# QKV projection moved from fp32 to three split float32r matmuls, with the SBUF overlays, zero fills and semaphores rearranged to make room

A Trainium2 kernel in raw Bass, reviewed for correctness before it was run.

## The reference

~~~python
import numpy as np
import jax
import jax.numpy as jnp
def _softmax(x, axis=-1):
    return jax.nn.softmax(x, axis=axis)
def _gelu(x):
    return jax.nn.gelu(x, approximate=True)
def _silu(x):
    return jax.nn.silu(x)
def _sigmoid(x):
    return jax.nn.sigmoid(x)
def _layernorm(x, axis=-1, eps=1e-05):
    m = jnp.mean(x, axis=axis, keepdims=True)
    v = jnp.var(x, axis=axis, keepdims=True)
    return (x - m) / jnp.sqrt(v + eps)
def _scatter_add(tgt, idx, src, axis=0):
    return tgt.at[idx].add(src)
def _segment_sum(src, seg, n):
    return jax.ops.segment_sum(src, seg, n)
kernel_name = 'mk_sandwich_d1_jaxref_r8_cbb9bd'
def setup_inputs(seed: int=0):
    np.random.seed(seed)
    _w = jnp.asarray
    def _L0_attn_setup():
        import jax, jax.numpy as jnp
        import numpy as np
        B, S, E, H = (2, 256, 512, 32)
        D = E // H
        ROPE_BASE = 10000.0
        MASK_VAL = -66504.0
        def _rope(x, cos, sin):
            x1, x2 = jnp.split(x, 2, axis=-1)
            return jnp.concatenate([x1 * cos - x2 * sin, x2 * cos + x1 * sin], axis=-1)
        key = jax.random.key(seed)
        k1, k2, k3, k4, k5 = jax.random.split(key, 5)
        return {'hidden_states': jax.random.normal(k1, (B, S, E), dtype=jnp.float32), 'qkv_w': jax.random.normal(k2, (E, 3 * E), dtype=jnp.float32) * 0.02, 'qkv_b': jax.random.normal(k3, (3 * E,), dtype=jnp.float32) * 0.02, 'out_w': jax.random.normal(k4, (E, E), dtype=jnp.float32) * 0.02, 'out_b': jax.random.normal(k5, (E,), dtype=jnp.float32) * 0.02}
    _L0_attn_in = _L0_attn_setup()
    def _L0_ffn_setup():
        import jax, jax.numpy as jnp
        import numpy as np
        H = 512
        I = 256
        E = 16
        TOPK = 4
        SI = 256
        key = jax.random.key(seed)
        ks = jax.random.split(key, 9)
        s = 0.02
        return {'hidden_states': jax.random.normal(ks[0], (2, 256, H), dtype=jnp.float32), 'gate_w': jax.random.normal(ks[1], (E, H), dtype=jnp.float32) * s, 'bias': jnp.zeros((E,), dtype=jnp.float32), 'Wg': jax.random.normal(ks[2], (E, I, H), dtype=jnp.float32) * s, 'Wu': jax.random.normal(ks[3], (E, I, H), dtype=jnp.float32) * s, 'Wd': jax.random.normal(ks[4], (E, H, I), dtype=jnp.float32) * s, 'Sg': jax.random.normal(ks[5], (SI, H), dtype=jnp.float32) * s, 'Su': jax.random.normal(ks[6], (SI, H), dtype=jnp.float32) * s, 'Sd': jax.random.normal(ks[7], (H, SI), dtype=jnp.float32) * s}
    _L0_ffn_in = _L0_ffn_setup()
    _d = {'L0_attn_hidden_states': _L0_attn_in['hidden_states'], 'L0_attn_qkv_w': _L0_attn_in['qkv_w'], 'L0_attn_qkv_b': _L0_attn_in['qkv_b'], 'L0_attn_out_w': _L0_attn_in['out_w'], 'L0_attn_out_b': _L0_attn_in['out_b'], 'L0_ffn_gate_w': _L0_ffn_in['gate_w'], 'L0_ffn_bias': _L0_ffn_in['bias'], 'L0_ffn_Wg': _L0_ffn_in['Wg'], 'L0_ffn_Wu': _L0_ffn_in['Wu'], 'L0_ffn_Wd': _L0_ffn_in['Wd'], 'L0_ffn_Sg': _L0_ffn_in['Sg'], 'L0_ffn_Su': _L0_ffn_in['Su'], 'L0_ffn_Sd': _L0_ffn_in['Sd']}
    _x0 = _d['L0_attn_hidden_states']
    _d['L0_attn_hidden_states'] = jax.random.normal(jax.random.fold_in(jax.random.key(seed), 1), (2, 512, 512), dtype=_x0.dtype)
    del _x0
    return _d
def reference(L0_attn_hidden_states, L0_attn_qkv_w, L0_attn_qkv_b, L0_attn_out_w, L0_attn_out_b, L0_ffn_gate_w, L0_ffn_bias, L0_ffn_Wg, L0_ffn_Wu, L0_ffn_Wd, L0_ffn_Sg, L0_ffn_Su, L0_ffn_Sd):
    def _L0_attn_ref(hidden_states, qkv_w, qkv_b, out_w, out_b):
        import jax, jax.numpy as jnp
        import numpy as np
        B, S, E, H = (2, 256, 512, 32)
        D = E // H
        ROPE_BASE = 10000.0
        MASK_VAL = -66504.0
        def _rope(x, cos, sin):
            x1, x2 = jnp.split(x, 2, axis=-1)
            return jnp.concatenate([x1 * cos - x2 * sin, x2 * cos + x1 * sin], axis=-1)
        b, s, e = hidden_states.shape
        qkv = hidden_states @ qkv_w + qkv_b
        q, k, v = jnp.split(qkv, 3, axis=-1)
        q = q.reshape(b, s, H, D)
        k = k.reshape(b, s, H, D)
        v = v.reshape(b, s, H, D)
        half = D // 2
        inv_freq = 1.0 / ROPE_BASE ** (jnp.arange(0, half, dtype=jnp.float32) / half)
        ang = jnp.arange(s, dtype=jnp.float32)[:, None] * inv_freq[None, :]
        cos = jnp.cos(ang)[None, :, None, :]
        sin = jnp.sin(ang)[None, :, None, :]
        q = _rope(q, cos, sin)
        k = _rope(k, cos, sin)
        scale = 1.0 / jnp.sqrt(jnp.asarray(D, dtype=hidden_states.dtype))
        scores = jnp.einsum('bqhd,bkhd->bhqk', q, k) * scale
        causal = jnp.tril(jnp.ones((s, s), dtype=scores.dtype))
        scores = scores + (1.0 - causal) * MASK_VAL
        probs = jax.nn.softmax(scores, axis=-1)
        ctx = jnp.einsum('bhqk,bkhd->bqhd', probs, v).reshape(b, s, e)
        return ctx @ out_w + out_b
    def _L0_ffn_ref(hidden_states, gate_w, bias, Wg, Wu, Wd, Sg, Su, Sd):
        import jax, jax.numpy as jnp
        import numpy as np
        H = 512
        I = 256
        E = 16
        TOPK = 4
        SI = 256
        orig_shape = hidden_states.shape
        x = hidden_states.reshape(-1, orig_shape[-1])
        scores = jax.nn.sigmoid(x @ gate_w.T) + bias
        topk_w, topk_idx = jax.lax.top_k(scores, TOPK)
        topk_w = topk_w / (jnp.sum(topk_w, axis=-1, keepdims=True) + 1e-20)
        cw = jnp.sum(jax.nn.one_hot(topk_idx, E, dtype=x.dtype) * topk_w[..., None], axis=1)
        g = jnp.einsum('th,eih->eti', x, Wg)
        u = jnp.einsum('th,eih->eti', x, Wu)
        z = jax.nn.silu(g) * u
        zw = z * cw.T[:, :, None]
        out = jnp.einsum('eti,ehi->th', zw, Wd)
        out = out + jax.nn.silu(x @ Sg.T) * (x @ Su.T) @ Sd.T
        return out.reshape(orig_shape)
    x = L0_attn_hidden_states
    x = x + _layernorm(_L0_attn_ref(_layernorm(x, axis=-1), L0_attn_qkv_w, L0_attn_qkv_b, L0_attn_out_w, L0_attn_out_b), axis=-1)
    x = x + _layernorm(_L0_ffn_ref(_layernorm(x, axis=-1), L0_ffn_gate_w, L0_ffn_bias, L0_ffn_Wg, L0_ffn_Wu, L0_ffn_Wd, L0_ffn_Sg, L0_ffn_Su, L0_ffn_Sd), axis=-1)
    return x
_drawn_inputs = setup_inputs
def setup_inputs(seed=0):
    import zlib
    import numpy as np
    out = dict(_drawn_inputs(seed))
    spreads = {'L0_ffn_bias': (0.0, 0.1)}
    factors = {}
    for name, (base, spread) in spreads.items():
        noise = np.random.default_rng([zlib.crc32(name.encode()), seed]).standard_normal(out[name].shape)
        drawn = base * np.exp(spread * noise) if base else spread * noise
        out[name] = jnp.asarray(drawn.astype(out[name].dtype))
    for name, factor in factors.items():
        out[name] = (out[name] * factor).astype(out[name].dtype)
    return out
~~~

## The kernel before

This version passed the check below.

Parts that the change does not touch are left out, as marked.

~~~python
from contextlib import ExitStack
import concourse.bass as bass
from concourse import mybir
F32 = mybir.dt.float32
F32R = mybir.dt.float32r
BF16 = mybir.dt.bfloat16
I32 = mybir.dt.int32
U32 = mybir.dt.uint32
ALU = mybir.AluOpType
ACT = mybir.ActivationFunctionType
AX = mybir.AxisListType
P = 128
B, S, E = 2, 512, 512
H, D = 32, 16
T = B * S
NT = T // P
TB = S // P
KE = E // P
NP = B * H // 2
STK = 64
NX, TOPK, FI = 16, 4, 256
KF = FI // P
MAXT = T * TOPK // P + NX - 1
TT = MAXT + 3
EPS = 1e-5
MASKED_BITS = 0xC782
ONE_BITS = 0x3F80
WSLOT = 3 * KE * FI
RING = 4
def build(nc, x, qkv_w, qkv_b, out_w, out_b, gate, ebias, wg, sg, sd,
          ident, mask, tri, rope, tok, less, steps, out):
    ctx = ExitStack()
    with ctx:
        def sb(name, shape, dt=F32):
            return ctx.enter_context(nc.sbuf_tensor(name, shape, dt))
        def sem(name):
            return ctx.enter_context(nc.semaphore(name))
        bank = [ctx.enter_context(nc.psum_tensor(f"bank{i}", [P, 512], F32)) for i in range(8)]
        ident_sb = sb("ident_sb", [P, P])
        identb = sb("identb", [P, P], BF16)
        mask_sb = sb("mask_sb", [P, P], BF16)
        rope_sb = sb("rope_sb", [P, TB, 4, D])
        outb_sb = sb("outb_sb", [P, E])
        x_sb = sb("x_sb", [P, NT, E])
        stats = sb("stats", [P, NT, 6])
        mv = sb("mv", [P, NT, 2])
        rstd = sb("rstd", [P, NT])
        shift = sb("shift", [P, NT])
        nwt = sb("nwt", [P, 2, NT])
        work = sb("work", [P, 10240])
        qkvw_sb = work[:, 0:6144].rearrange("p (k n) -> p k n", k=KE)
        xn = work[:, 6144:7168].rearrange("p (r e) -> p r e", r=2)
        xT = work[:, 7168:8192].rearrange("p (r k q) -> p r k q", r=2, k=KE)
        qkraw = work[:, 8192:10240].rearrange("p (r f h d) -> p r f h d", r=2, f=2, h=H)
        probs = work[:].rearrange("p (r u c q) -> p r u c q", r=2, u=2, c=5)
        outw_sb = sb("outw_sb", [P, KE, E])
        rot = sb("rot", [P, 2, H, D])
        big = sb("big", [P, 16384])
        qkr = big[:, 0:8192].rearrange("p (b f u t c) -> p b f u t c", b=B, f=2, u=H // 2, t=TB)
        vaug = big[:, 8192:16384].rearrange("p (t h d) -> p t h d", t=NT, h=H)
        mneg = sb("mneg", [P, 2, 8], F32R)
        mT = sb("mT", [8, 2, P])
        rsum = sb("rsum", [P, TB, 4])
        cx = sb("cx", [P, NT, E])
        s_const = sem("const_loaded")
        s_xin = [sem(f"x_loaded{b}") for b in range(B)]
        s_w = [sem(f"{f}_weights_loaded") for f in "qkv"]
        s_idl = sem("identity_loaded")
        s_ow = sem("out_weights_loaded")
        s_idb = sem("identity_in_bf16")
        s_init = sem("buffers_initialised")
        dch = sem("vector_chain")
        pch = sem("pool_chain")
        s_xn = sem("xn_ready")
        s_xtr = sem("x_transposed")
        s_xT = sem("xT_ready")
        s_qkv = sem("qkv_done")
        s_raw = sem("qkv_evacuated")
        s_rot = sem("rope_sin_part_ready")
        s_rope = sem("rope_done")
        s_st = sem("stacks_ready")
        s_hi = sem("stacks_high_parts_ready")
        s_trq = sem("q_stacks_transposed")
        s_tr = sem("k_stacks_transposed")
        s_qe = sem("q_evacuated")
        s_kf = sem("k_evacuated")
        s_mx = sem("max_scores_done")
        s_red = sem("max_reduced")
# ... lines 89 to 97 left out
        s_cx = sem("ctx_normalised")
        hT = work[:, 0:4096].rearrange("p (k t) -> p k t", k=KE)
        ctxT = work[:, 4096:5120].rearrange("p (r k q) -> p r k q", r=2, k=KE)
        sgu_sb = work[:, 5120:7168].rearrange("p (k n) -> p k n", k=KE)
        sd_sb = work[:, 7168:8192].rearrange("p (k n) -> p k n", k=KF)
        zs = work[:, 8192:10240].rearrange("p (k t) -> p k t", k=KF)
        ring = big[:, 0:RING * WSLOT]
        above = big[:, 12288:14336].rearrange("p (t e f) -> p t e f", t=NT, e=NX)
        equal = big[:, 14336:16384].rearrange("p (t e f) -> p t e f", t=NT, e=NX)
        gate_sb = sb("gate_sb", [P, KE, NX])
        ebias_sb = sb("ebias_sb", [P, NX])
        less_sb = sb("less_sb", [P, NX, NX])
# ... lines 110 to 125 left out
        sl_f = sb("sl_f", [P, NT, TOPK])
        sl_i = sb("sl_i", [P, 2, NT, TOPK], U32)
        sl_at = sb("sl_at", [P, 2, NT, TOPK])
        empty = sb("empty", [P, TT])
# ... lines 130 to 132 left out
        table = sb("table", [P, TT, 2], I32)
        gidx = sb("gidx", [P, 2], U32)
        smeta = sb("smeta", [P, 2, 2], I32)
        loop = big[:, 12288:16384]
        hg = loop[:, 0:1024].rearrange("p (r e) -> p r e", r=2)
        hTt = loop[:, 1024:2048].rearrange("p (r k q) -> p r k q", r=2, k=KE)
        th = loop[:, 2048:2560].rearrange("p (r f) -> p r f", r=2)
        act_z = loop[:, 2560:3072].rearrange("p (r f) -> p r f", r=2)
        z = loop[:, 3072:3584].rearrange("p (r f) -> p r f", r=2)
        zT = loop[:, 3584:4096].rearrange("p (r k q) -> p r k q", r=2, k=KF)
        y = outw_sb[:, 0:2, :]
        sth = outw_sb[:, 2:4, :]
        stacks = ExitStack()
        qst, kst, qS, kA, kB = [stacks.enter_context(nc.sbuf_tensor(name, shape, F32R)) for name, shape in (
            ("qst", [P, 2, TB, 2, STK]), ("kst", [P, 2, TB, 2, STK]), ("qS", [P, 4, S]), ("kA", [P, 4, S]), ("kB", [P, 4, S]))]
        cT = stacks.enter_context(nc.sbuf_tensor("cT", [P, 2, S], F32))
        qkvb_sb = stacks.enter_context(nc.sbuf_tensor("qkvb_sb", [P, 3 * E], F32))
        stacks.close()
        in_tile = sb("in_tile", [P, NT, TOPK, P], F32R)
        entry = sb("entry", [P, NT * TOPK, TT, 3], F32R)
        in_column = sb("in_column", [P, TB * TOPK, TT])
        values = sb("values", [P, NT, TOPK, 3], F32R)
        pick = sb("pick", [P, NT, TOPK, NX])
        h_rows = nc.dram_tensor("h_rows", (T + P, E), F32).ap()
        acc = nc.dram_tensor("acc_rows", (T + P, E), F32).ap()
        s_rc = sem("router_constants_loaded")
        s_ctr = sem("ctx_rows_turned")
        s_ctT = sem("ctxT_ready")
        s_op = sem("out_projected")
# ... lines 162 to 200 left out
        s_sca = sem("spare_row_stored_then_y_scattered")
        s_scd = sem("scatters_seen_plus_3")
        s_gi = sem("gathers_begun")
        s_ix = sem("gather_index_ready")
        s_mdone = sem("all_scattered")
        s_acc = [sem(f"acc_loaded{i}") for i in range(NT // 2)]
        s_fin = [sem(f"rows_final{b}") for b in range(B)]
        s_out = sem("out_stored")
        block = ctx.enter_context(nc.Block())
        TRQ, TRK, MX, ST, PVB, MISC = bank[0], bank[1], bank[2:4], bank[4:6], bank[6], bank[7]
        def heads(u):
            return u // (NP // B), 2 * (u % (NP // B))
        @block.sync
        def _(sp):
            def load_x(b):
                sp.dma_start(x_sb[:, b * TB:(b + 1) * TB, :],
                             x[b * S:(b + 1) * S, :].rearrange("(t p) e -> p t e", p=P)).then_inc(s_xin[b], 16)
            load_x(0)
            sp.dma_start(ident_sb[:], ident).then_inc(s_idl, 16)
            for f in range(3):
                sp.dma_start(qkvw_sb[:, :, f * E:(f + 1) * E],
                             qkv_w[:, f * E:(f + 1) * E].rearrange("(k p) n -> p k n", p=P)).then_inc(s_w[f], 16)
            sp.dma_start(qkvb_sb[:], qkv_b.rearrange("(o n) -> o n", o=1).broadcast_to([P, 3 * E])).then_inc(s_const, 16)
            sp.dma_start(rope_sb[:], rope.rearrange("(t p) f d -> p t f d", p=P)).then_inc(s_const, 16)
            load_x(1)
            sp.dma_start(mask_sb[:], mask.bitcast(BF16)).then_inc(s_const, 16)
            sp.dma_start(outb_sb[:], out_b.rearrange("(o n) -> o n", o=1).broadcast_to([P, E])).then_inc(s_ow, 16)
            sp.dma_start(outw_sb[:], out_w.rearrange("(k p) n -> p k n", p=P)).then_inc(s_ow, 16)
            for u in range(NP):
                sp.wait_ge(s_mc, u + 1)
                for h in range(2):
                    sp.dma_start(qS[64 * h + 32:64 * h + 33, u % 4, :].bitcast(F32).rearrange("o (i q) -> o i q", q=P),
                                 mT[4 * h:4 * h + 4, u % 2, :]).then_inc(s_md[u % 4], 16)
            sp.dma_start(gate_sb[:], gate.rearrange("(k p) n -> p k n", p=P)).then_inc(s_rc, 16)
            sp.dma_start(ebias_sb[:], ebias.rearrange("(o n) -> o n", o=1).broadcast_to([P, NX])).then_inc(s_rc, 16)
            sp.dma_start(less_sb[:], less.rearrange("(o e) f -> o e f", o=1).broadcast_to([P, NX, NX])).then_inc(s_rc, 16)
            sp.dma_start(steps_sb[:], steps.rearrange("(o n) -> o n", o=1).broadcast_to([P, P])).then_inc(s_rc, 16)
            sp.dma_start(tri_sb[:], tri.bitcast(BF16)).then_inc(s_rc, 16)
            sp.dma_start(tok_sb[:], tok).then_inc(s_rc, 16)
            sp.wait_ge(s_cx, NP // 2)
# ... lines 241 to 245 left out
            for t in range(NT):
                sp.wait_ge(s_h, t + 1)
                sp.dma_start(h_rows[t * P:(t + 1) * P, :], cx[:, t, :]).then_inc(s_hst, 16)
            for t in range(NT):
                sp.wait_ge(s_sy, t + 1)
# ... lines 251 to 264 left out
            for i in range(NT // 2):
                sp.dma_start(cx[:, 2 * i:2 * i + 2, :],
                             acc[2 * i * P:2 * (i + 1) * P, :].rearrange("(t p) e -> p t e", p=P)).then_inc(s_acc[i], 16)
            for t in range(0, NT, 2):
                sp.wait_ge(s_fin[t // TB], t % TB + 2)
                sp.dma_start(out[t * P:(t + 2) * P, :].rearrange("(t p) e -> p t e", p=P),
                             x_sb[:, t:t + 2, :]).then_inc(s_out, 16)
            sp.wait_ge(s_out, 16 * NT // 2)
        @block.gpsimd
        def _(pool):
            n = [0]
            def link(ins):
                n[0] += 1
                ins.then_inc(pch, 1)
                pool.wait_ge(pch, n[0])
            pool.memset(qst[:].bitcast(U32), 0)
            pool.memset(kst[:].bitcast(U32), 0)
            link(pool.memset(kA[:].bitcast(U32), 0))
            link(pool.memset(kst[:, :, :, :, 32:33].bitcast(F32), 1.0))
            link(pool.memset(vaug[:, :, :, 17:32], 0.0))
            pool.memset(vaug[:, :, :, 16:17], 1.0)
            pool.memset(kB[:].bitcast(U32), 0).then_inc(s_init, 1)
            pool.wait_ge(s_const, 48)
            def rope_rot(t):
                pool.wait_ge(s_raw, 2 * t + 1)
                if t >= 1:
                    pool.wait_ge(s_rope, t)
                raw = qkraw[:, t % 2]
                for half in range(2):
                    lo, hi = 8 * half, 8 * (1 - half)
                    for f in range(2):
                        ins = pool.tensor_tensor(
                            rot[:, f, :, lo:lo + 8], raw[:, f, :, hi:hi + 8],
                            rope_sb[:, t % TB, 2 + f:3 + f, lo:lo + 8].broadcast_to([P, H, 8]), ALU.mult)
# ... lines 299 to 301 left out
            def low_parts(u):
                b, h0 = heads(u)
                pool.wait_ge(s_hi, u + 1)
                for f, st, low in ((0, qst, 48), (1, kst, 16)):
                    o = st[:, u % 2].rearrange("p t h c -> p (t h) c")
                    src = qkr[:, b, f, h0 // 2].rearrange("p t (h d) -> p (t h) d", d=D)
                    ins = pool.tensor_tensor(o[:, :, low:low + 16], src, o[:, :, 0:16].bitcast(F32), ALU.subtract)
                ins.then_inc(s_st, 1)
            def zero_masked(u, first, last):
                pb = probs[:, (u // 2) % 2, u % 2]
                for c, view in ((2, pb[:, 0:2, 0:128]),
                                (3, pb[:, 2, :].rearrange("p (d q) -> p d q", q=P)[:, 0:4:3, :]),
                                (4, pb[:, 3, :].rearrange("p (d q) -> p d q", q=P)[:, 0:4:3, :]),
                                (5, pb[:, 4, :].rearrange("p (d q) -> p d q", q=P)[:, 0:4:2, :]))[first:last]:
                    pool.wait_ge(s_ex, 5 * u + c)
                    pat = [[0, k] for k in view.shape[1:-1]] + [[1, P]]
                    ins = pool.affine_select(out=view, in_=view, compare_op=ALU.is_ge, fill=0.0, base=0,
                                             pattern=pat, channel_multiplier=-1)
                if last == 4:
                    ins.then_inc(s_zf, 1)
            low_parts(0)
            low_parts(1)
            rope_rot(NT - 1)
            for s in range(NP + 2):
                if s >= 2:
                    zero_masked(s - 2, 0, 2)
                if s + 2 < NP:
                    low_parts(s + 2)
                if s >= 2:
                    zero_masked(s - 2, 2, 4)
            pool.wait_ge(s_h, 1)
            pool.dma_start(h_rows[T:T + P, :], cx[:, 0, :]).then_inc(s_sca, 16)
            for b in range(B):
                pool.wait_ge(s_col, b + 1)
                pool.tensor_tensor(entry[:, b * TB * TOPK:(b + 1) * TB * TOPK],
# ... lines 337 to 339 left out
            def gather(i, par, after):
                if after is not None:
                    pool.wait_ge(s_tx, after)
                pool.tensor_copy(gidx[:, par:par + 1], table[:, bass.ds(i, 1), 0].bitcast(U32)).then_inc(s_ix, 1)
                pool.wait_ge(s_ix, i + 1)
                pool.sem_inc(s_gi, 1)
# ... lines 346 to 349 left out
            def scatter(j, par):
                pool.wait_ge(s_ye, j + 4)
                pool.wait_ge(s_sca, 16 * j + 16)
                pool.sem_inc(s_scd, 1)
                pool.indirect_dma_start(acc, bass.IndirectOffsetOnAxis(smeta[:, par, 0:1].bitcast(U32), 0),
                                        y[:, par, :], None, compute_op=ALU.add).then_inc(s_sca, 16)
            pool.wait_ge(s_plan, 1)
# ... lines 357 to 369 left out
                    gather(i + 2, 1 - r, i + 1)
                    meta(i - 1, r)
                    scatter(i - 1, r)
            meta(2 * n2, 0)
            scatter(2 * n2, 0)
            pool.wait_ge(s_sca, 32 * n2 + 32)
            pool.sem_inc(s_mdone, 1)
            for t in range(TB):
                pool.wait_ge(s_nd, t + 1)
                pool.tensor_tensor(x_sb[:, t, :], x_sb[:, t, :], cx[:, t, :], ALU.add).then_inc(s_fin[0], 1)
        @block.scalar
        def _(act):
            for t in range(NT):
                act.wait_ge(s_xtr, t + 1)
                if t >= 2:
                    act.wait_ge(s_qkv, t - 1)
                act.activation(xT[:, t % 2].rearrange("p k q -> p (k q)"), bank[6 + t % 2][:], ACT.Copy).then_inc(s_xT, 1)
            act.wait_ge(s_init, 1)
            def q_evac(u):
                act.wait_ge(s_trq, u + 1)
                if u >= 4:
                    act.wait_ge(s_sc, 5 * (u - 3))
                act.activation(qS[:, u % 4, :], TRQ[:], ACT.Copy).then_inc(s_qe, 1)
            def k_evac(u):
                act.wait_ge(s_tr, u + 1)
                if u >= 4:
                    act.wait_ge(s_sc, 5 * (u - 3))
                act.activation(kA[0:64, u % 4, :], TRK[0:64, :], ACT.Copy)
                act.activation(kB[64:128, u % 4, :], TRK[64:128, :], ACT.Copy).then_inc(s_kf, 1)
            def max_rows(u):
                act.wait_ge(s_mt, u + 1)
                if u >= 2:
                    act.wait_ge(s_md[(u - 2) % 4], 32 * ((u - 2) // 4 + 1))
                act.activation(mT[:, u % 2, :], MISC[0:8, 0:P], ACT.Copy).then_inc(s_mc, 1)
            def exp(u, c):
                act.wait_ge(s_sc, 5 * u + c + 1)
                if c == 0 and u == 0:
                    act.wait_ge(s_rope, NT)
                if c == 0 and u % 2 == 0 and u >= 4:
                    act.wait_ge(s_pv, u // 2 - 1)
                act.activation(probs[:, (u // 2) % 2, u % 2, c, :], ST[(5 * u + c) % 2][:], ACT.Exp).then_inc(s_ex, 1)
            q_evac(0)
            k_evac(0)
            for s in range(NP + 2):
                for c in range(5):
                    if c == 1 and 1 <= s <= NP:
                        max_rows(s - 1)
                    if s >= 2:
                        exp(s - 2, c)
                    if c == 0 and s + 1 < NP:
                        q_evac(s + 1)
                    if c == 2 and s + 1 < NP:
                        k_evac(s + 1)
            for t in range(NT):
                act.wait_ge(s_ctr, t + 1)
                if t >= 2:
                    act.wait_ge(s_op, t - 1)
                act.activation(ctxT[:, t % 2].rearrange("p k q -> p (k q)"), bank[t % 2][:], ACT.Copy).then_inc(s_ctT, 1)
            for b in range(B):
                for t in range(b * TB, (b + 1) * TB):
                    act.wait_ge(s_htr, t + 1)
                    act.activation(hT[:, :, t * P:(t + 1) * P], bank[t % 2][:].rearrange("p (k q) -> p k q", k=KE),
                                   ACT.Copy).then_inc(s_hT, 1)
                act.wait_ge(s_lg, b + 1)
                act.activation(score[:, b * TB:(b + 1) * TB, :].rearrange("p t e -> p (t e)"),
# ... lines 435 to 440 left out
            for t in range(NT):
                act.wait_ge(s_sdn, t + 1)
                if t >= 2:
                    act.wait_ge(s_syst[t % 2], 16 * (t // 2 + (t % 2 == 0)))
                act.activation(y[:, t % 2, :], bank[t % 4][:], ACT.Copy).then_inc(s_sy, 1)
            def rows_evac(i, par):
                act.wait_ge(s_tx, i + 1)
                act.activation(hTt[:, par].rearrange("p k q -> p (k q)"), bank[par][:], ACT.Copy).then_inc(s_he, 1)
            def tanh(i, par):
                act.wait_ge(s_gu, i + 1)
                act.wait_ge(s_z, i)
                act.activation(th[:, par, :], bank[2 + par][:, 0:FI], ACT.Tanh, scale=0.5).then_inc(s_th, 1)
            def y_evac(j, par):
                act.wait_ge(s_dn, j + 1)
                act.wait_ge(s_ms, j + 1)
                act.wait_ge(s_scd, j + 2)
                act.activation(y[:, par, :], bank[6 + par][:], ACT.Copy, scale=smeta[:, par, 1:2].bitcast(F32)).then_inc(s_ye, 1)
            act.wait_ge(s_syst[0], 16 * (NT // 2 + 1))
            act.wait_ge(s_syst[1], 16 * (NT // 2))
# ... lines 460 to 473 left out
            for b in range(B):
                act.wait_ge(s_rs, b + 1)
                for t in range(b * TB, (b + 1) * TB):
                    act.activation(cx[:, t, :], cx[:, t, :], ACT.Identity, bias=shift[:, t:t + 1],
                                   scale=rstd[:, t:t + 1]).then_inc(s_nd, 1)
        @block.vector
        def _(dve):
# ... lines 481 to 495 left out
            def row_stats(src, b):
                tiles = slice(b * TB, (b + 1) * TB)
                for t in range(b * TB, (b + 1) * TB):
                    last = dve.bn_stats(stats[:, t, :], src[:, t, :])
                link(last)
                for t in range(b * TB, (b + 1) * TB):
                    last = dve.bn_aggr(mv[:, t, :], stats[:, t, :])
                link(last)
                rsqrt(rstd[:, tiles], mv[:, tiles, 1], (nwt[:, 0, tiles], nwt[:, 1, tiles]))
            def norm(t):
                if t >= 2:
                    dve.wait_ge(s_xtr, t - 1)
                dve.tensor_scalar(xn[:, t % 2, :], x_sb[:, t, :], mv[:, t, 0:1], rstd[:, t:t + 1],
                                  ALU.subtract, ALU.mult).then_inc(s_xn, 1)
            dve.wait_ge(s_xin[0], 16)
            row_stats(x_sb, 0)
            norm(0)
            norm(1)
            dve.wait_ge(s_xin[1], 16)
            row_stats(x_sb, 1)
            dve.wait_ge(s_idl, 16)
            dve.tensor_copy(identb[:], ident_sb[:]).then_inc(s_idb, 1)
            dve.wait_ge(s_init, 1)
            dve.wait_ge(s_const, 48)
            def bias(t):
                dve.wait_ge(s_qkv, t + 1)
                raw = qkraw[:, t % 2]
                for f in range(2):
                    ins = dve.tensor_tensor(raw[:, f], bank[3 * (t % 2) + f][:], qkvb_sb[:, f * E:(f + 1) * E], ALU.add)
                ins.then_inc(s_raw, 1)
                dve.tensor_tensor(vaug[:, t, :, 0:16], bank[3 * (t % 2) + 2][:].rearrange("p (h d) -> p h d", d=D),
                                  qkvb_sb[:, 2 * E:].rearrange("p (h d) -> p h d", d=D), ALU.add).then_inc(s_raw, 1)
                dve.wait_ge(s_raw, 2 * t + 2)
            def rope_cos(t):
                for f in range(2):
                    ins = dve.tensor_tensor(qkr[:, t // TB, f, :, t % TB, :].rearrange("p u (h d) -> p u h d", d=D),
                                            qkraw[:, t % 2, f].rearrange("p (u h) d -> p u h d", h=2),
                                            rope_sb[:, t % TB, f:f + 1, :].rearrange("p o (q d) -> p o q d", q=1)
                                            .broadcast_to([P, H // 2, 2, D]), ALU.mult)
# ... lines 535 to 541 left out
            def high_parts(u):
# ... lines 543 to 545 left out
                if heads(u)[1] == 0:
                    dve.wait_ge(s_rope, TB * (b + 1))
                for f, st, again in ((0, qst, 16), (1, kst, 48)):
                    o = st[:, u % 2].rearrange("p t h (g c) -> p (t h) g c", c=16)
                    src = qkr[:, b, f, h0 // 2].rearrange("p t (h o d) -> p (t h) o d", o=1, d=D)
                    ins = dve.tensor_copy(o[:, :, 0:again // 16 + 1:again // 16, :], src.broadcast_to([P, 2 * TB, 2, D]))
                ins.then_inc(s_hi, 1)
            def maxima(u, c):
                o = mneg[:, u % 2].rearrange("p (h i) -> p h i", i=TB)
                dve.wait_ge(s_mx, 6 * u + c + 1)
                if c == 0 and u >= 2:
                    dve.wait_ge(s_mt, u - 1)
                bk = MX[(6 * u + c) % 2]
# ... lines 559 to 565 left out
            def ctx_evac(g):
                dve.wait_ge(s_pv, g + 1)
                if g >= 2:
                    dve.wait_ge(s_ct, g - 1)
                dve.tensor_copy(cT[:, g % 2, :], PVB[:]).then_inc(s_ce, 1)
            def ctx_norm(g):
                b, h0 = heads(2 * g)
                dve.wait_ge(s_ct, g + 1)
                v = MISC[:].rearrange("p (i h d) -> p i h d", i=TB, d=32)
                link(dve.reciprocal(rsum[:], v[:, :, :, 16]))
                dve.tensor_tensor(cx[:, b * TB:(b + 1) * TB, h0 * D:(h0 + 4) * D].rearrange("p i (h d) -> p i h d", d=D),
                                  v[:, :, :, 0:16], rsum[:].rearrange("p i (h o) -> p i h o", o=1).broadcast_to([P, TB, 4, D]),
                                  ALU.mult).then_inc(s_cx, 1)
            for t in range(NT):
                if t + 2 < NT:
                    norm(t + 2)
                bias(t)
                if t >= 1:
                    rope_sin(t - 1)
                if t == TB:
                    high_parts(0)
                    high_parts(1)
                if t < NT - 1:
                    rope_cos(t)
            for s in range(NP + 6):
                for c in range(6):
                    if s < NP:
                        maxima(s, c)
                    if (s, c) == (0, 2):
                        rope_cos(NT - 1)
                    if (s, c) == (0, 4):
                        rope_sin(NT - 1)
                    if c == 0 and s >= 6 and s % 2 == 0 and (s - 6) // 2 < NP // 2:
                        ctx_evac((s - 6) // 2)
                    if c == 3 and s + 2 < NP:
                        high_parts(s + 2)
                    if c == 4 and s >= 6 and s % 2 == 0 and (s - 6) // 2 < NP // 2:
                        ctx_norm((s - 6) // 2)
            dve.wait_ge(s_ow, 32)
            for b in range(B):
                tiles = range(b * TB, (b + 1) * TB)
                for t in tiles:
                    dve.wait_ge(s_op, t + 1)
                    dve.tensor_tensor(cx[:, t, :], bank[2 + t % 4][:], outb_sb[:], ALU.add).then_inc(s_a, 1)
                dve.wait_ge(s_a, TB * (b + 1))
                row_stats(cx, b)
                for t in tiles:
                    last = dve.tensor_scalar(cx[:, t, :], cx[:, t, :], mv[:, t, 0:1], rstd[:, t:t + 1], ALU.subtract, ALU.mult)
                link(last)
                for t in tiles:
                    last = dve.tensor_tensor(x_sb[:, t, :], x_sb[:, t, :], cx[:, t, :], ALU.add)
                link(last)
                row_stats(x_sb, b)
                for t in tiles:
                    dve.tensor_scalar(cx[:, t, :], x_sb[:, t, :], mv[:, t, 0:1], rstd[:, t:t + 1],
                                      ALU.subtract, ALU.mult).then_inc(s_h, 1)
            def shared_z(c):
                half, m = c // 2, c % 2
# ... lines 624 to 629 left out
            def rank_by_score(b):
                ts = slice(b * TB, (b + 1) * TB)
                shape = [P, TB, NX, NX]
                dve.wait_ge(s_tanh, b + 1)
                link(dve.tensor_scalar(score[:, ts], score[:, ts], 0.5, 0.5, ALU.mult, ALU.add))
                link(dve.tensor_tensor(score[:, ts], score[:, ts], ebias_sb[:].rearrange("p (o e) -> p o e", o=1)
                                       .broadcast_to([P, TB, NX]), ALU.add))
                mine = score[:, ts].rearrange("p t (e o) -> p t e o", o=1).broadcast_to(shape)
                other = score[:, ts].rearrange("p t (o f) -> p t o f", o=1).broadcast_to(shape)
                dve.tensor_tensor(above[:, ts], other, mine, ALU.is_gt)
# ... lines 640 to 729 left out
            for b in range(B):
                for i in range(TB // 2):
                    dve.wait_ge(s_acc[b * TB // 2 + i], 16)
                row_stats(cx, b)
                tiles = slice(b * TB, (b + 1) * TB)
                dve.scalar_tensor_tensor(out=shift[:, tiles], in0=mv[:, tiles, 0], scalar=-1.0, in1=rstd[:, tiles],
                                         op0=ALU.mult, op1=ALU.mult).then_inc(s_rs, 1)
            for t in range(TB, NT):
                dve.wait_ge(s_nd, t + 1)
                dve.tensor_tensor(x_sb[:, t, :], x_sb[:, t, :], cx[:, t, :], ALU.add).then_inc(s_fin[1], 1)
        @block.tensor
        def _(pe):
            pe.wait_ge(s_idl, 16)
            def turn_x(t):
                pe.wait_ge(s_xn, t + 1)
                if t >= 2:
                    pe.wait_ge(s_xT, t - 1)
                for k in range(KE):
                    mm = pe.transpose(bank[6 + t % 2][:, k * P:(k + 1) * P], xn[:, t % 2, k * P:(k + 1) * P], ident_sb[:])
                mm.then_inc(s_xtr, 1)
            turn_x(0)
            for t in range(NT):
                if t + 1 < NT:
                    turn_x(t + 1)
                pe.wait_ge(s_xT, t + 1)
                if t >= 2:
                    pe.wait_ge(s_raw, 2 * (t - 1))
                for f in range(3):
                    if t == 0:
                        pe.wait_ge(s_w[f], 16)
                    for k in range(KE):
                        mm = pe.matmul(bank[3 * (t % 2) + f][:], xT[:, t % 2, k, :], qkvw_sb[:, k, f * E:(f + 1) * E],
                                       start=(k == 0), stop=(k == KE - 1))
                mm.then_inc(s_qkv, 1)
            pe.wait_ge(s_raw, 2 * (NT - 1))
            def turn_q(u):
                pe.wait_ge(s_st, u + 1)
                if u >= 1:
                    pe.wait_ge(s_qe, u)
                for i in range(TB):
                    mm = pe.transpose(TRQ[:, i * P:(i + 1) * P], qst[:, u % 2, i].rearrange("p h c -> p (h c)").bitcast(F32), ident_sb[:])
                mm.then_inc(s_trq, 1)
            def turn_k(u):
                if u >= 1:
                    pe.wait_ge(s_kf, u)
                for i in range(TB):
                    mm = pe.transpose(TRK[:, i * P:(i + 1) * P], kst[:, u % 2, i].rearrange("p h c -> p (h c)").bitcast(F32), ident_sb[:])
                mm.then_inc(s_tr, 1)
            def max_scores(u, c):
                if c == 0:
                    pe.wait_ge(s_kf, u + 1)
                q = qS[:, u % 4, :]
                n = 6 * u + c
                if n >= 2:
# ... lines 784 to 786 left out
                for h in ((0, 1) if c < 2 else (c % 2,)):
                    o = MX[n % 2][:, (h * w if c < 2 else 0):][:, 0:w]
                    pe.matmul(o, q[:, i * P:(i + 1) * P], (kA, kB)[h][:, u % 4, 0:w], start=True, stop=True)
                    mm = pe.matmul(o[:, w - P:w], identb[:], mask_sb[:], start=False, stop=True, skip_group_check=True)
                mm.then_inc(s_mx, 1)
# ... lines 792 to 798 left out
            def scores(u, c):
# ... lines 800 to 804 left out
                for h, j, at in (((0, 0, 0),), ((1, 0, 0),), ((0, 1, 0), (0, 3, 384)),
                                 ((1, 1, 0), (1, 3, 384)), ((0, 2, 0), (1, 2, 256)))[c]:
                    mm = pe.matmul(ST[n % 2][:, at:at + S - j * P], (kA, kB)[h][:, u % 4, j * P:(j + 1) * P],
                                   qS[:, u % 4, j * P:], start=True, stop=True)
                mm.then_inc(s_sc, 1)
            def pv(g, j):
# ... lines 811 to 815 left out
                for h in range(4):
                    c, at = ((h % 2, 0), (2 + h % 2, 0), (4, 256 * (h % 2)), (2 + h % 2, 384))[j]
                    mm = pe.matmul(PVB[32 * h:32 * h + 32, j * P:], vaug[:, b * TB + j, h0 + h, :],
                                   probs[:, g % 2, h // 2, c, at:at + S - j * P], start=(j == 0), stop=True,
                                   skip_group_check=True)
                if j == TB - 1:
                    mm.then_inc(s_pv, 1)
            def turn_ctx(g):
                pe.wait_ge(s_ce, g + 1)
                pe.wait_ge(s_mc, min(2 * g + 6, NP))
                if g >= 1:
                    pe.wait_ge(s_cx, g)
                for i in range(TB):
                    mm = pe.transpose(MISC[:, i * P:(i + 1) * P], cT[:, g % 2, i * P:(i + 1) * P], ident_sb[:])
                mm.then_inc(s_ct, 1)
            turn_q(0)
            turn_k(0)
            pe.wait_ge(s_raw, 2 * NT)
            pe.wait_ge(s_const, 48)
            pe.wait_ge(s_idb, 1)
            for s in range(NP + 6):
                for c in range(6):
                    if 2 <= s < NP + 2 and c >= 1:
                        scores(s - 2, c - 1)
                    if s < NP:
                        max_scores(s, c)
                    if c == 0 and s + 1 < NP:
                        turn_q(s + 1)
                    if c == 1:
                        if s + 1 < NP:
                            turn_k(s + 1)
                        if 1 <= s <= NP:
                            turn_max(s - 1)
                    g = (s - 4) // 2
                    if c in (2, 5) and s >= 4 and g < NP // 2:
                        pv(g, 2 * (s % 2) + (c == 5))
                    if c == 3 and s >= 6 and s % 2 == 0 and (s - 6) // 2 < NP // 2:
                        turn_ctx((s - 6) // 2)
            pe.wait_ge(s_cx, NP // 2)
            pe.wait_ge(s_ow, 32)
            def turn_rows(t):
                if t >= 2:
                    pe.wait_ge(s_ctT, t - 1)
                for k in range(KE):
                    mm = pe.transpose(bank[t % 2][:, k * P:(k + 1) * P], cx[:, t, k * P:(k + 1) * P], ident_sb[:])
                mm.then_inc(s_ctr, 1)
            turn_rows(0)
            for t in range(NT):
# ... lines 864 to 866 left out
                if t >= 4:
                    pe.wait_ge(s_a, t - 3)
                for k in range(KE):
                    mm = pe.matmul(bank[2 + t % 4][:], ctxT[:, t % 2, k, :], outw_sb[:, k, :], start=(k == 0), stop=(k == KE - 1))
                mm.then_inc(s_op, 1)
            def turn_h(t):
                pe.wait_ge(s_h, t + 1)
                if t >= 2:
                    pe.wait_ge(s_hT, t - 1)
                for k in range(KE):
                    mm = pe.transpose(bank[t % 2][:, k * P:(k + 1) * P], cx[:, t, k * P:(k + 1) * P], ident_sb[:])
                mm.then_inc(s_htr, 1)
            def logits(t):
# ... lines 880 to 1009 left out
def kernel(**inputs):
# ... lines 1011 to 1036 left out
    args = {k: nc.dram_tensor(f"in_{k}", v.shape, mybir.dt.from_np(v.dtype), kind="ExternalInput").ap() for k, v in arrays.items()}
    args["out"] = nc.dram_tensor("out_0", (T, E), F32, kind="ExternalOutput").ap()
# ... lines 1039 to 1042 left out
~~~

## The change

The change replaces the fp32 QKV projection with float32r matmuls on split operands, x = x_hi + x_lo and w = w_hi + w_lo, and accumulates hi·hi, hi·lo and lo·hi in one PSUM group. ScalarE rounds the high parts, while VectorE and GpSimd subtract to get the low parts. The extra operands live in SBUF that the attention phase uses later: w_raw, xn, qkraw and x_hi under `work`, w_lo under cx and outw_sb, w_hi and x_lo under qS, kA, kB and cT. The zero fills of kA and kB shrink to the halves that are never evacuated, and they run after the last projection.

~~~diff
--- before.py
+++ after.py
@@ -46,23 +46,29 @@
         mv = sb("mv", [P, NT, 2])
         rstd = sb("rstd", [P, NT])
         shift = sb("shift", [P, NT])
         nwt = sb("nwt", [P, 2, NT])
+        parts = ExitStack()
+        def part(name, shape, dt=F32R):
+            return parts.enter_context(nc.sbuf_tensor(name, shape, dt))
+        w_raw = part("w_raw", [P, KE, 3 * E], F32)
+        xn = part("xn", [P, 2, E], F32)
+        qkraw = part("qkraw", [P, 2, 2, H, D], F32)
+        x_hi = part("x_hi", [P, 2, KE, P])
+        parts.close()
         work = sb("work", [P, 10240])
-        qkvw_sb = work[:, 0:6144].rearrange("p (k n) -> p k n", k=KE)
-        xn = work[:, 6144:7168].rearrange("p (r e) -> p r e", r=2)
-        xT = work[:, 7168:8192].rearrange("p (r k q) -> p r k q", r=2, k=KE)
-        qkraw = work[:, 8192:10240].rearrange("p (r f h d) -> p r f h d", r=2, f=2, h=H)
         probs = work[:].rearrange("p (r u c q) -> p r u c q", r=2, u=2, c=5)
+        w_lo = part("w_lo", [P, KE, 3 * E])
+        parts.close()
+        cx = sb("cx", [P, NT, E])
         outw_sb = sb("outw_sb", [P, KE, E])
         rot = sb("rot", [P, 2, H, D])
         big = sb("big", [P, 16384])
         qkr = big[:, 0:8192].rearrange("p (b f u t c) -> p b f u t c", b=B, f=2, u=H // 2, t=TB)
         vaug = big[:, 8192:16384].rearrange("p (t h d) -> p t h d", t=NT, h=H)
         mneg = sb("mneg", [P, 2, 8], F32R)
         mT = sb("mT", [8, 2, P])
         rsum = sb("rsum", [P, TB, 4])
-        cx = sb("cx", [P, NT, E])
         s_const = sem("const_loaded")
         s_xin = [sem(f"x_loaded{b}") for b in range(B)]
         s_w = [sem(f"{f}_weights_loaded") for f in "qkv"]
         s_idl = sem("identity_loaded")
@@ -72,9 +78,13 @@
         dch = sem("vector_chain")
         pch = sem("pool_chain")
         s_xn = sem("xn_ready")
         s_xtr = sem("x_transposed")
-        s_xT = sem("xT_ready")
+        s_xT = sem("x_high_parts_ready")
+        s_xl = sem("x_low_parts_ready")
+        s_wh = sem("weights_high_parts_ready")
+        s_wl = [sem(f"{f}_weights_low_parts_ready") for f in "qkv"]
+        s_kz = sem("unused_rows_zeroed")
         s_qkv = sem("qkv_done")
         s_raw = sem("qkv_evacuated")
         s_rot = sem("rope_sin_part_ready")
         s_rope = sem("rope_done")
@@ -142,12 +152,17 @@
         zT = loop[:, 3584:4096].rearrange("p (r k q) -> p r k q", r=2, k=KF)
         y = outw_sb[:, 0:2, :]
         sth = outw_sb[:, 2:4, :]
         stacks = ExitStack()
-        qst, kst, qS, kA, kB = [stacks.enter_context(nc.sbuf_tensor(name, shape, F32R)) for name, shape in (
-            ("qst", [P, 2, TB, 2, STK]), ("kst", [P, 2, TB, 2, STK]), ("qS", [P, 4, S]), ("kA", [P, 4, S]), ("kB", [P, 4, S]))]
-        cT = stacks.enter_context(nc.sbuf_tensor("cT", [P, 2, S], F32))
-        qkvb_sb = stacks.enter_context(nc.sbuf_tensor("qkvb_sb", [P, 3 * E], F32))
+        def stack(name, shape, dt=F32R):
+            return stacks.enter_context(nc.sbuf_tensor(name, shape, dt))
+        qkvb_sb = stack("qkvb_sb", [P, 3 * E], F32)
+        qst, kst = stack("qst", [P, 2, TB, 2, STK]), stack("kst", [P, 2, TB, 2, STK])
+        w_hi = part("w_hi", [P, KE, 3 * E])
+        x_lo = part("x_lo", [P, 2, KE, P])
+        parts.close()
+        qS, kA, kB = stack("qS", [P, 4, S]), stack("kA", [P, 4, S]), stack("kB", [P, 4, S])
+        cT = stack("cT", [P, 2, S], F32)
         stacks.close()
         in_tile = sb("in_tile", [P, NT, TOPK, P], F32R)
         entry = sb("entry", [P, NT * TOPK, TT, 3], F32R)
         in_column = sb("in_column", [P, TB * TOPK, TT])
@@ -209,23 +224,28 @@
         block = ctx.enter_context(nc.Block())
         TRQ, TRK, MX, ST, PVB, MISC = bank[0], bank[1], bank[2:4], bank[4:6], bank[6], bank[7]
         def heads(u):
             return u // (NP // B), 2 * (u % (NP // B))
+        def split_low(engine, f):
+            cols = slice(f * E, (f + 1) * E)
+            engine.tensor_tensor(w_lo[:, :, cols], w_raw[:, :, cols], w_hi[:, :, cols].bitcast(F32),
+                                 ALU.subtract).then_inc(s_wl[f], 1)
         @block.sync
         def _(sp):
             def load_x(b):
                 sp.dma_start(x_sb[:, b * TB:(b + 1) * TB, :],
                              x[b * S:(b + 1) * S, :].rearrange("(t p) e -> p t e", p=P)).then_inc(s_xin[b], 16)
             load_x(0)
             sp.dma_start(ident_sb[:], ident).then_inc(s_idl, 16)
             for f in range(3):
-                sp.dma_start(qkvw_sb[:, :, f * E:(f + 1) * E],
+                sp.dma_start(w_raw[:, :, f * E:(f + 1) * E],
                              qkv_w[:, f * E:(f + 1) * E].rearrange("(k p) n -> p k n", p=P)).then_inc(s_w[f], 16)
             sp.dma_start(qkvb_sb[:], qkv_b.rearrange("(o n) -> o n", o=1).broadcast_to([P, 3 * E])).then_inc(s_const, 16)
             sp.dma_start(rope_sb[:], rope.rearrange("(t p) f d -> p t f d", p=P)).then_inc(s_const, 16)
             load_x(1)
             sp.dma_start(mask_sb[:], mask.bitcast(BF16)).then_inc(s_const, 16)
             sp.dma_start(outb_sb[:], out_b.rearrange("(o n) -> o n", o=1).broadcast_to([P, E])).then_inc(s_ow, 16)
+            sp.wait_ge(s_qkv, NT)
             sp.dma_start(outw_sb[:], out_w.rearrange("(k p) n -> p k n", p=P)).then_inc(s_ow, 16)
             for u in range(NP):
                 sp.wait_ge(s_mc, u + 1)
                 for h in range(2):
@@ -278,13 +298,13 @@
                 ins.then_inc(pch, 1)
                 pool.wait_ge(pch, n[0])
             pool.memset(qst[:].bitcast(U32), 0)
             pool.memset(kst[:].bitcast(U32), 0)
-            link(pool.memset(kA[:].bitcast(U32), 0))
+            pool.wait_ge(s_wh, 1)
+            split_low(pool, 0)
             link(pool.memset(kst[:, :, :, :, 32:33].bitcast(F32), 1.0))
             link(pool.memset(vaug[:, :, :, 17:32], 0.0))
-            pool.memset(vaug[:, :, :, 16:17], 1.0)
-            pool.memset(kB[:].bitcast(U32), 0).then_inc(s_init, 1)
+            pool.memset(vaug[:, :, :, 16:17], 1.0).then_inc(s_init, 1)
             pool.wait_ge(s_const, 48)
             def rope_rot(t):
                 pool.wait_ge(s_raw, 2 * t + 1)
                 if t >= 1:
@@ -320,8 +340,10 @@
                 if last == 4:
                     ins.then_inc(s_zf, 1)
             low_parts(0)
             low_parts(1)
+            pool.wait_ge(s_qkv, NT)
+            pool.memset(kA[64:128].bitcast(U32), 0).then_inc(s_kz, 1)
             rope_rot(NT - 1)
             for s in range(NP + 2):
                 if s >= 2:
                     zero_masked(s - 2, 0, 2)
@@ -378,13 +400,23 @@
                 pool.wait_ge(s_nd, t + 1)
                 pool.tensor_tensor(x_sb[:, t, :], x_sb[:, t, :], cx[:, t, :], ALU.add).then_inc(s_fin[0], 1)
         @block.scalar
         def _(act):
-            for t in range(NT):
+            def x_high(t):
                 act.wait_ge(s_xtr, t + 1)
                 if t >= 2:
                     act.wait_ge(s_qkv, t - 1)
-                act.activation(xT[:, t % 2].rearrange("p k q -> p (k q)"), bank[6 + t % 2][:], ACT.Copy).then_inc(s_xT, 1)
+                act.activation(x_hi[:, t % 2].rearrange("p k q -> p (k q)"), bank[6 + t % 2][:], ACT.Copy).then_inc(s_xT, 1)
+            def w_high(f):
+                act.wait_ge(s_w[f], 16)
+                act.activation(w_hi[:, :, f * E:(f + 1) * E], w_raw[:, :, f * E:(f + 1) * E], ACT.Copy).then_inc(s_wh, 1)
+            w_high(0)
+            x_high(0)
+            x_high(1)
+            w_high(1)
+            w_high(2)
+            for t in range(2, NT):
+                x_high(t)
             act.wait_ge(s_init, 1)
             def q_evac(u):
                 act.wait_ge(s_trq, u + 1)
                 if u >= 4:
@@ -510,8 +542,19 @@
             dve.wait_ge(s_xin[0], 16)
             row_stats(x_sb, 0)
             norm(0)
             norm(1)
+            def x_low(t):
+                dve.wait_ge(s_xT, t + 1)
+                if t >= 2:
+                    dve.wait_ge(s_qkv, t - 1)
+                dve.tensor_tensor(x_lo[:, t % 2].rearrange("p k q -> p (k q)"), bank[6 + t % 2][:],
+                                  x_hi[:, t % 2].rearrange("p k q -> p (k q)").bitcast(F32), ALU.subtract).then_inc(s_xl, 1)
+            x_low(0)
+            x_low(1)
+            for f in (1, 2):
+                dve.wait_ge(s_wh, f + 1)
+                split_low(dve, f)
             dve.wait_ge(s_xin[1], 16)
             row_stats(x_sb, 1)
             dve.wait_ge(s_idl, 16)
             dve.tensor_copy(identb[:], ident_sb[:]).then_inc(s_idb, 1)
@@ -578,16 +621,19 @@
                                   ALU.mult).then_inc(s_cx, 1)
             for t in range(NT):
                 if t + 2 < NT:
                     norm(t + 2)
+                if 2 <= t + 1 < NT:
+                    x_low(t + 1)
                 bias(t)
                 if t >= 1:
                     rope_sin(t - 1)
                 if t == TB:
                     high_parts(0)
                     high_parts(1)
                 if t < NT - 1:
                     rope_cos(t)
+            dve.memset(kB[0:64].bitcast(U32), 0).then_inc(s_kz, 1)
             for s in range(NP + 6):
                 for c in range(6):
                     if s < NP:
                         maxima(s, c)
@@ -742,25 +788,28 @@
             pe.wait_ge(s_idl, 16)
             def turn_x(t):
                 pe.wait_ge(s_xn, t + 1)
                 if t >= 2:
-                    pe.wait_ge(s_xT, t - 1)
+                    pe.wait_ge(s_xl, t - 1)
                 for k in range(KE):
                     mm = pe.transpose(bank[6 + t % 2][:, k * P:(k + 1) * P], xn[:, t % 2, k * P:(k + 1) * P], ident_sb[:])
                 mm.then_inc(s_xtr, 1)
             turn_x(0)
             for t in range(NT):
                 if t + 1 < NT:
                     turn_x(t + 1)
-                pe.wait_ge(s_xT, t + 1)
+                pe.wait_ge(s_xl, t + 1)
                 if t >= 2:
                     pe.wait_ge(s_raw, 2 * (t - 1))
                 for f in range(3):
                     if t == 0:
-                        pe.wait_ge(s_w[f], 16)
+                        pe.wait_ge(s_wl[f], 1)
+                    cols = slice(f * E, (f + 1) * E)
                     for k in range(KE):
-                        mm = pe.matmul(bank[3 * (t % 2) + f][:], xT[:, t % 2, k, :], qkvw_sb[:, k, f * E:(f + 1) * E],
-                                       start=(k == 0), stop=(k == KE - 1))
+                        for lhs, rhs in ((x_hi, w_hi), (x_hi, w_lo), (x_lo, w_hi)):
+                            mm = pe.matmul(bank[3 * (t % 2) + f][:], lhs[:, t % 2, k, :], rhs[:, k, cols],
+                                           start=(k == 0 and lhs is x_hi and rhs is w_hi),
+                                           stop=(k == KE - 1 and lhs is x_lo))
                 mm.then_inc(s_qkv, 1)
             pe.wait_ge(s_raw, 2 * (NT - 1))
             def turn_q(u):
                 pe.wait_ge(s_st, u + 1)
@@ -830,8 +879,9 @@
                 mm.then_inc(s_ct, 1)
             turn_q(0)
             turn_k(0)
             pe.wait_ge(s_raw, 2 * NT)
+            pe.wait_ge(s_kz, 2)
             pe.wait_ge(s_const, 48)
             pe.wait_ge(s_idb, 1)
             for s in range(NP + 6):
                 for c in range(6):
~~~

## The check

The check is the build for the chip, then a run in the instruction-level simulator with its race detector on. The run must end, and the outputs must be finite and agree with the reference within bounds. The ways it can end:

A. it passes
B. a data race: two accesses to the same memory (SBUF, PSUM or DRAM) that nothing orders, a PSUM bank conflict among them
C. a semaphore race: a wait that different increments can meet, or an increment or clear that is not ordered with a wait and can change what the wait sees
D. deadlock or hang: instructions wait on each other for ever, whether the build finds the cycle, the simulator stops, or the run times out
E. NaN or inf turns up in an output or on the way
F. wrong values: finite, but they differ from the reference by more than the check allows
G. a read of memory that was never written or still holds another tile's data, or an access out of bounds
H. the build refuses the kernel: no space, an operand or instruction that the hardware rules do not allow, or a check of the builder such as low-precision accumulation
I. the chip stops the program with an error

## The review, before the run

**Overlays, in floats per partition.** The first group is 6144+1024+2048+1024 = 10240, exactly `work`. w_lo is 6144, equal to cx 4096 plus outw_sb 2048. w_hi plus x_lo is 7168, equal to qS, kA, kB (2048 each) plus cT 1024. Every `parts.close()` pops the newest allocations, so the stack order holds and the footprint does not grow.

**Reuse of overlaid memory.**
- probs over w_raw, xn, qkraw and x_hi: `exp(0, 0)` waits on `s_sc` and on `act.wait_ge(s_rope, NT)`. PE took `s_wl` and `s_xl` before its matmuls, so all readers are covered. Safe.
- outw_sb over w_lo: `sp.wait_ge(s_qkv, NT)` precedes the load. cx is first written after `s_ct`. Safe.
- qS and the evacuated halves of kA and kB over w_hi: `s_trq` and `s_tr` come from PE instructions issued after the last projection. Safe.
- kA[64:128]: Pool waits `s_qkv` NT. kB[0:64]: DVE has passed `bias(NT-1)`, which waits `s_qkv` 8. PE waits `s_kz` 2, the sum of both increments, before `max_scores`. The zeroed and evacuated halves are disjoint partitions. Safe.
- in_tile, entry and pick now lie over other stack tensors, but those are finished before routing starts.

**Double buffers.** x_hi[t%2] is rewritten after `s_qkv` t-1. PE's matmul t-2 had waited `s_xl` t-1, so DVE's read is covered too. Banks 6 and 7: `x_low` waits `s_xT`, so ACT has left the bank. `turn_x(t)` waits `s_xl` t-1, so both readers are finished. There is no bank conflict.

**Progress.** At PE trip t, `turn_x(t+1)` needs norm(t+1) from DVE trip t-1 and x_low(t-1) from trip t-2. DVE's x_low(t+1) needs that transpose and `s_qkv` t, both available before bias(t). w_high(0), x_high(0..1), w_high(1..2) match the order of DVE's waits. No cycle was found. Waits on `s_wh` of 1, 2 and 3 meet increments from one engine in order.

**PSUM groups and numerics.** `start` is true only for k=0 hi·hi, `stop` only for the last lo·hi. The dropped lo·lo term is negligible, and the attention scores already use this split. The shapes match existing F32R matmuls.

**Least trusted place: the GpSimd prologue.** `pool.memset(kst[:].bitcast(U32), 0)` and `pool.memset(kst[:, :, :, :, 32:33].bitcast(F32), 1.0)` write the same bytes in column 32.

Previously `link(pool.memset(kA[:].bitcast(U32), 0))` stood between them. Its increment of `pch` came after the two stack fills, and Pool waited for it before writing the ones. The change moves that memset and takes the wait with it.

What stands between them now is `pool.wait_ge(s_wh, 1)`, which ScalarE increments with no regard to Pool, and `split_low(pool, 0)`, which increments `s_wl[0]` without Pool waiting on it. The remaining `link` is attached to the second write, so it waits after the overlap.

So two writes to kst column 32 have program order alone between them. The Trainium skill's "GPSIMD Engine Reference" says completion of a Pool instruction does not hold back the next one. Its measured stale case concerns reads across cores. Here each core overwrites its own partitions, so the values would probably be right. A detector that wants a completion wait would still report a write-after-write race. The code elsewhere treats same-engine dependencies as needing one, as in `dve.wait_ge(s_raw, 2 * t + 2)` and DVE's own `link`. Whether the detector exempts same-engine writes is the open point. Linking the zero fill of kst would restore the order.

Chances: A 0.37, B 0.53, C 0.01, D 0.02, E 0.01, F 0.02, G 0.01, H 0.02, I 0.01.

Forecast: B.

## The result

The version failed with a data race.

~~~text
RaceCondition: Single-core race (core 0)
WRITE(kst) without proper synchronization with prior op WRITE(kst) which is Pool instruction #6, but this WRITE is only synchronized with Pool instructions through #4.
Prior Instruction I-389 :  PL Memset out=[dt.uint32@kst_set:[[1024, 128], [1, 1024]]] mode=Const constant=0 
Current Instruction I-392 :  PL Memset out=[dt.float32@kst_set+32:[[1024, 128], [64, 16]]] mode=Const constant=1065353216  update:S[pool_chain]++1
~~~

## The repair

A later version passed the same check. Against the failing version:

~~~diff
--- before.py
+++ after.py
@@ -77,19 +77,20 @@
         s_init = sem("buffers_initialised")
         dch = sem("vector_chain")
         pch = sem("pool_chain")
         s_xn = sem("xn_ready")
         s_xtr = sem("x_transposed")
         s_xT = sem("x_high_parts_ready")
         s_xl = sem("x_low_parts_ready")
         s_wh = sem("weights_high_parts_ready")
         s_wl = [sem(f"{f}_weights_low_parts_ready") for f in "qkv"]
-        s_kz = sem("unused_rows_zeroed")
+        s_az0 = sem("kA_unused_rows_zeroed")
+        s_bz0 = sem("kB_unused_rows_zeroed")
         s_qkv = sem("qkv_done")
         s_raw = sem("qkv_evacuated")
         s_rot = sem("rope_sin_part_ready")
         s_rope = sem("rope_done")
         s_st = sem("stacks_ready")
         s_hi = sem("stacks_high_parts_ready")
         s_trq = sem("q_stacks_transposed")
         s_tr = sem("k_stacks_transposed")
         s_qe = sem("q_evacuated")
@@ -292,19 +293,19 @@
             sp.wait_ge(s_out, 16 * NT // 2)
         @block.gpsimd
         def _(pool):
             n = [0]
             def link(ins):
                 n[0] += 1
                 ins.then_inc(pch, 1)
                 pool.wait_ge(pch, n[0])
             pool.memset(qst[:].bitcast(U32), 0)
-            pool.memset(kst[:].bitcast(U32), 0)
+            link(pool.memset(kst[:].bitcast(U32), 0))
             pool.wait_ge(s_wh, 1)
             split_low(pool, 0)
             link(pool.memset(kst[:, :, :, :, 32:33].bitcast(F32), 1.0))
             link(pool.memset(vaug[:, :, :, 17:32], 0.0))
             pool.memset(vaug[:, :, :, 16:17], 1.0).then_inc(s_init, 1)
             pool.wait_ge(s_const, 48)
             def rope_rot(t):
                 pool.wait_ge(s_raw, 2 * t + 1)
                 if t >= 1:
@@ -336,19 +337,21 @@
                     pool.wait_ge(s_ex, 5 * u + c)
                     pat = [[0, k] for k in view.shape[1:-1]] + [[1, P]]
                     ins = pool.affine_select(out=view, in_=view, compare_op=ALU.is_ge, fill=0.0, base=0,
                                              pattern=pat, channel_multiplier=-1)
                 if last == 4:
                     ins.then_inc(s_zf, 1)
             low_parts(0)
             low_parts(1)
             pool.wait_ge(s_qkv, NT)
-            pool.memset(kA[64:128].bitcast(U32), 0).then_inc(s_kz, 1)
+            pool.wait_ge(s_st, 2)
+            pool.memset(kA[64:128].bitcast(U32), 0).then_inc(s_az0, 1)
+            pool.wait_ge(s_az0, 1)
             rope_rot(NT - 1)
             for s in range(NP + 2):
                 if s >= 2:
                     zero_masked(s - 2, 0, 2)
                 if s + 2 < NP:
                     low_parts(s + 2)
                 if s >= 2:
                     zero_masked(s - 2, 2, 4)
             pool.wait_ge(s_h, 1)
@@ -626,19 +629,19 @@
                     x_low(t + 1)
                 bias(t)
                 if t >= 1:
                     rope_sin(t - 1)
                 if t == TB:
                     high_parts(0)
                     high_parts(1)
                 if t < NT - 1:
                     rope_cos(t)
-            dve.memset(kB[0:64].bitcast(U32), 0).then_inc(s_kz, 1)
+            dve.memset(kB[0:64].bitcast(U32), 0).then_inc(s_bz0, 1)
             for s in range(NP + 6):
                 for c in range(6):
                     if s < NP:
                         maxima(s, c)
                     if (s, c) == (0, 2):
                         rope_cos(NT - 1)
                     if (s, c) == (0, 4):
                         rope_sin(NT - 1)
                     if c == 0 and s >= 6 and s % 2 == 0 and (s - 6) // 2 < NP // 2:
@@ -874,19 +877,20 @@
                 pe.wait_ge(s_mc, min(2 * g + 6, NP))
                 if g >= 1:
                     pe.wait_ge(s_cx, g)
                 for i in range(TB):
                     mm = pe.transpose(MISC[:, i * P:(i + 1) * P], cT[:, g % 2, i * P:(i + 1) * P], ident_sb[:])
                 mm.then_inc(s_ct, 1)
             turn_q(0)
             turn_k(0)
             pe.wait_ge(s_raw, 2 * NT)
-            pe.wait_ge(s_kz, 2)
+            pe.wait_ge(s_az0, 1)
+            pe.wait_ge(s_bz0, 1)
             pe.wait_ge(s_const, 48)
             pe.wait_ge(s_idb, 1)
             for s in range(NP + 6):
                 for c in range(6):
                     if 2 <= s < NP + 2 and c >= 1:
                         scores(s - 2, c - 1)
                     if s < NP:
                         max_scores(s, c)
                     if c == 0 and s + 1 < NP:
~~~

## Which parts matter

Each of these was run through the same check:

- only the part of the repair at lines 301 to 301 (from `pool.memset(kst[:].bitcast(U32), 0)`) of the failing version: failed with a data race ("RaceCondition: Serialization hazard (Pool instruction with Q7 core 4 writing SBUF partitions 64-79 then Pool instruction with Q7 core 0 writing SBUF partitions 64-79): the earlier instruction is Pool instruction #43 and engine Pool is only synchronized with Pool instructions through #35 when the current instruction issues; two Q7 cores both reading, or both writing, the same 16 SBUF partitions at the same time can corrupt data and hang the Pool engine (seen on trn2 hardware). Make the Pool engine wait for the earlier instruction's completion before it is")
- the repair without its part at lines 301 to 301 (from `pool.memset(kst[:].bitcast(U32), 0)`) of the failing version: failed with a data race, as before

## Why

The message names two Pool memsets on `kst`. One is `pool.memset(kst[:].bitcast(U32), 0)`, printed with a constant of 0 over all 1024 words of each partition. The other is `link(pool.memset(kst[:, :, :, :, 32:33].bitcast(F32), 1.0))`, printed at `kst_set+32` with step 64, count 16 and constant 1065353216, the bits of 1.0. Every word of the second write was covered by the first.

In the version before, `link(pool.memset(kA[:].bitcast(U32), 0))` stood between them. `link` puts an increment of `pch` on its instruction and makes Pool wait for it. That increment came after both stack fills in Pool's stream, so it ordered the zeros before the ones. The change moved the kA fill to after the projection, and the wait left with it.

What stands there now gives Pool no news of its own fills. `pool.wait_ge(s_wh, 1)` is met by ScalarE's `w_high`, which waits only for `s_w`. `split_low(pool, 0)` increments `s_wl[0]`, and only PE waits for that. The `link` on the ones takes effect after the second write. The zero fill is Pool instruction #6, and Pool is known to be finished only through #4.

The repair's `link(pool.memset(kst[:].bitcast(U32), 0))` puts a completion wait back between the two writes. That is real ordering, not a way to silence the check. Without this line the rest of the repair fails as before, so it is necessary.

It is not sufficient. With this line alone the check stops at a second hazard that the first one hid: one Pool instruction whose Q7 core 4 writes partitions 64-79, then one whose core 0 writes 64-79. A Pool instruction that starts at partition 64 and hands its first sixteen partitions to core 0 matches `pool.memset(kA[64:128].bitcast(U32), 0)`. The earlier one looks like an instruction on all 128 partitions, such as the last subtraction of `low_parts(1)`. The old kA fill covered all partitions, so the change brought in this shape as well.

The conflict is over partitions written by two cores, not over shared bytes. `pool.wait_ge(s_qkv, NT)` does not help, because it reports PE's projections, and nothing they waited for includes `low_parts(1)`. `pool.wait_ge(s_st, 2)` does, since the last instruction of each `low_parts` increments `s_st`.

`pool.wait_ge(s_az0, 1)` guards the other side, between the kA fill and `rope_rot(NT - 1)`, which again writes all partitions. A wait for 1 needs a semaphore that DVE does not increment as well: DVE also incremented `s_kz`, so a wait for 1 on it could be met by DVE's fill of kB. That explains `s_az0` and `s_bz0`. The kB line and PE's two waits follow from the split. PE's old `pe.wait_ge(s_kz, 2)` already needed both fills.

The runs treat everything outside line 301 as one piece. They show that something in it is needed but do not separate the `s_st` wait, the `s_az0` wait and the semaphore split. The second message names no buffer, so its match to these lines is a reading of the code. The projection, its PSUM groups and the SBUF overlays are untouched by the repair, and the repaired version passes with them.

## On a chip

For the `kst` pair nothing shown proves harm: both memsets start at partition 0, and by the skill page "GPSIMD Engine Reference" each core takes its own share of the next instruction after finishing the last one, so the ones probably land after the zeros, though write over write is not measured there. The second hazard is more serious, since the tool's message says that two Q7 cores writing the same 16 partitions at once can corrupt data and hang the Pool engine, as seen on trn2 hardware.

## The review in hindsight

The review named the failing pair and the right letter. The deciding step was to ask what the moved kA memset had been doing besides zeroing kA: "The change moves that memset and takes the wait with it." It then checked that `s_wh` does not report Pool's own completion and that Pool does not wait on `s_wl[0]`, and it proposed the line that the repair uses.

It has one real flaw. It closed the moved fill with "kA[64:128]: Pool waits `s_qkv` NT" and "Safe". That checked the overlay with w_hi, PE's wait for both fills and the disjoint halves, but did not ask whether Pool's neighbouring instructions could conflict with the fill over partitions.

The code showed a Pool write starting at partition 64 between `low_parts(1)` and `rope_rot(NT - 1)`, which cover all partitions, with no wait for `low_parts(1)` before it and none for the fill after it. The rule that this breaks is known here from the tool message of the run with line 301 alone, which failed on a hazard of that shape. The proposed link would therefore not have been enough.

## What to carry to other kernels

When an instruction that carries a completion wait is moved, list everything that wait ordered, not only the buffer the instruction writes. A wait met by another engine says nothing about the engine's own earlier writes unless that engine's increment comes after a wait for them, direct or through other engines. On Pool, also check changes of start partition between instructions that no completion wait separates: by its message, the checker objects to two Q7 cores both reading, or both writing, the same 16 partitions without such a wait. After curing the first race, look for a second behind it, because the check stops at the first.
